# A change to a kernel

A Trainium2 kernel in raw Bass. Each change is traced through the code before it is run; then its result is given, and at the end why.

## The inputs

From the reference program:

~~~python
kernel_name = 'mk_vit_tower_d1_tok_img768_r4_45f281'
~~~

The reference program's inputs, by name, type and shape:

~~~text
x: float32 [32, 3, 64, 64]
L0_tok_W: float32 [192, 768]
L0_tok_b: float32 [192]
L0_attn_W_in: float32 [192, 768]
L0_attn_b_in: float32 [768]
L0_attn_conv_w: float32 [384, 1, 4]
L0_attn_conv_b: float32 [384]
L0_attn_W_x: float32 [384, 32]
L0_attn_b_x: float32 [32]
L0_attn_W_dt: float32 [384, 384]
L0_attn_b_dt: float32 [384]
L0_attn_W_out: float32 [384, 192]
L0_attn_b_out: float32 [192]
L0_ffn_ln1_w: float32 [192]
L0_ffn_ln1_b: float32 [192]
L0_ffn_ln2_w: float32 [192]
L0_ffn_ln2_b: float32 [192]
L0_ffn_attn_qkv_w: float32 [192, 576]
L0_ffn_attn_qkv_b: float32 [576]
L0_ffn_attn_proj_w: float32 [192, 192]
L0_ffn_attn_proj_b: float32 [192]
L0_ffn_w_g: float32 [192, 8]
L0_ffn_exp_fc_w: float32 [8, 192, 768]
L0_ffn_exp_fc_b: float32 [8, 1, 768]
L0_ffn_exp_proj_w: float32 [8, 768, 192]
L0_ffn_exp_proj_b: float32 [8, 1, 192]
~~~

## The kernel

This version passes the check below. Parts that the changes do not touch are left out, as marked.

~~~python
from contextlib import ExitStack
import numpy as np
import concourse.bass as bass
from concourse import mybir
from concourse.alu_op_type import AluOpType as ALU
F32 = mybir.dt.float32
BF16 = mybir.dt.bfloat16
I32 = mybir.dt.int32
ACT = mybir.ActivationFunctionType
AX_X = mybir.AxisListType.X
P = 128
B, T = 32, 16
N = B * T
NT = N // P
BT = P // T
D = 192
HALF = D // 2
PIX = 768
KP = PIX // P
PIECES = 6
INNER = 384
KI = INNER // P
S = 8
SS = S * S
TAPS = 4
HEADS, DH = 12, 16
HH = HEADS // 2
PAIR = 2 * DH
PAIRS = HALF // PAIR
U = 2
UB, UN = B // U, N // U
UT = NT // U
IP = P // PAIR
E, TOPK = 8, 2
CAP = 160
# ... lines 36 to 38 left out
QUAD = 4
REST = CAP - P
assert REST * QUAD == P
HB = 5
F = 768
KF = F // P
J = TOPK * NT
EPS = 1e-5
NEG = -1.0e30
ZERO = 256
WIN = INNER + S
PP_BIN, PP_CW, PP_CB, PP_FCB = 0, KI, KI + KI * TAPS, 2 * KI + KI * TAPS
PP_W = PP_FCB + E * KF
QP_L1W, QP_L1B, QP_L2W, QP_L2B, QP_QB, QP_KB, QP_W = 0, 2, 4, 6, 8, 10, 12
SP_DT, SP_C, SP_Z, SP_W = 0, 1, 2, 3
C_ID, C_TRI, C_ONE = 0, P, 2 * P
C_CM = 3 * P
C_TOKEN = C_CM + T
C_SLOT = C_TOKEN + NT * E * 3
C_BF = C_SLOT + CAP
C_HM = C_BF
C_BM = C_HM + 2
C_CHOICE = C_BM + 2
C_SEL = C_CHOICE + J * E
C_HALF = C_SEL + P
C_HOLE = C_HALF + 2 * NT
C_NHOLE = C_HOLE + E + E // QUAD
C_W = C_NHOLE + E + E // QUAD
PARTS = 3
NOWHERE = 1000.0
OUTPUTS = []
# ... lines 70 to 73 left out
SENT = len(OUTPUTS) - 2
WARM = (6, 22, 4, 8, 2, 20, 4, 12, 6, 3, 4, 4, 6, 6, 1)
IDLE0, IDLE1 = (5, 19, 27), (0, 7, 15, 23, 27)
O_BANK = ((7, 0, 3, 4), (1, 2, 5, 6))
H2_BANK = (5, 6, 7, 0)
PT_BANK = (5, 6, 6, 5)
X1_BANK = (7, 0, 3, 4)
def constants():
    c = np.zeros((P, C_W), np.float32)
    p = np.arange(P)
    c[:, C_ID:C_ID + P] = np.eye(P)
# ... lines 85 to 95 left out
    c[:, C_CHOICE:C_CHOICE + J * E] = np.tile(np.arange(E), J)
# ... lines 97 to 102 left out
def vit_block(nc, patches, tok_w, w_in, w_z, w_state, w_out, qkv_w, proj_w, gate_w, fc_w, pj_w,
              pp, qp, sp_par, rows, pj_b, consts, out):
    ctx = ExitStack()
    with ctx:
        def sb(name, shape, dt=F32):
            return ctx.enter_context(nc.sbuf_tensor(name, shape, dt))
        def sem(name):
            return ctx.enter_context(nc.semaphore(name))
        choice_out = nc.dram_tensor("choice_out", (J * P + SENT * P, D), F32).ap()
        bank = [ctx.enter_context(nc.psum_tensor(f"bank{i}", [P, 512], F32)) for i in range(8)]
# ... lines 113 to 129 left out
        pjw = sb("pjw", [P, E, KF, D])
        zeros = sb("zeros", [P, ZERO])
        h = sb("h", [P, NT, D])
        h2 = sb("h2", [P, NT, D])
# ... lines 134 to 157 left out
        top_score = sb("top_score", [HALF, 2 * UB])
        total = sb("total", [HALF, U, 2 * UB])
        prob = xc[0:HALF, 0:U, :]
        o_half = tokw[0:HALF, :, :].rearrange("p k d -> p (k d)")[:, 0:2 * N].rearrange(
            "p (u i n) -> p u i n", u=U, i=IP)
        oT = xT[:, :, :].rearrange("p c n -> p (c n)").rearrange("p (k i n) -> p k i n", k=2 * NT, i=IP)
        top = sb("top", [P, NT, 8])
        chosen = sb("chosen", [P, NT, 8], mybir.dt.uint32)
        hotb = sb("hotb", [P, J, E], BF16)
        gap = sb("gap", [P, NT])
        wgt = sb("wgt", [P, J])
        pos = sb("pos", [P, J, E])
        miss = sb("miss", [P, NT, E])
        place = sb("place", [P, NT, E])
        oh = sb("oh", [P, 2, NT, CAP], BF16)
        row_of = sb("row_of", [P, len(OUTPUTS), 4])
        put = sb("put", [P, SENT], I32)
        slot_token = sb("slot_token", [P, 2])
        in_tile = sb("in_tile", [P, 2, NT])
        slot_share = sb("slot_share", [P, 2])
        share = sb("share", [P, NT, QUAD])
        share2 = sb("share2", [P, NT, QUAD])
        share_part = sb("share_part", [P, PARTS, NT, QUAD], BF16)
        comb = xc[:, 0:2, :]
        bcw = sb("bcw", [P, KI])
        got = pat[:, 0:3, :].rearrange("p a b -> p (a b)").rearrange("p (j d) -> p j d", j=J)
        left = tokw[:, 0:NT, :]
        parts = pat[:, 3:KP, :].rearrange("p a b -> p (a b)").bitcast(BF16)[:, 0:PARTS * NT * D].rearrange(
            "p (n t d) -> p n t d", n=PARTS, t=NT)
        flat_conv = conv[:, :, :, :].rearrange("p x a b -> p (x a b)")
        xbT = flat_conv[0:HALF, len(OUTPUTS) * D:len(OUTPUTS) * D + 4 * CAP].rearrange("p (b c s) -> p b c s", b=2, c=2)
        y_rows = conv[:, :, :, :].rearrange("p x a b -> p (x a b)")[:, 0:len(OUTPUTS) * D].rearrange(
            "p (n d) -> p n d", d=D)
        token = cstb[:, C_TOKEN:C_TOKEN + NT * E * 3].rearrange("p (t e n) -> p t e n", t=NT, e=E)
        zeros_b = zeros[:].bitcast(BF16)
        ident = cst[:, C_ID:C_ID + P]
        hmask = cst[0:HALF, C_HM:C_HM + 2]
        bmask = cst[:, C_BM:C_BM + 2]
        in_tok = [sem(f"in_tok{i}") for i in range(PIECES)]
        in_cst, in_small, in_ssm, in_rows, in_attn, in_zero = (sem(n) for n in (
            "in_cst", "in_small", "in_ssm", "in_rows", "in_attn", "in_zero"))
        in_fc = [sem(f"in_fc{e}") for e in range(E)]
        in_pj = [sem(f"in_pj{e}") for e in range(E)]
        in_pjb = sem("in_pjb")
        zeros_ready, zero_rows = sem("zeros_ready"), sem("zero_rows")
        cstb_ready = sem("cstb_ready")
        tok_acc, ln_T, xz_acc, st_acc, ssm_acc, qk_acc, v_acc, s_acc, p_T, o_acc, x1_acc = (sem(n) for n in (
            "tok_acc", "ln_T", "xz_acc", "st_acc", "ssm_acc", "qk_acc", "v_acc", "s_acc", "p_T", "o_acc", "x1_acc"))
        lg_acc, pos_acc, xb_acc, fc_acc, pj_acc = (sem(n) for n in ("lg_acc", "pos_acc", "xb_acc", "fc_acc", "pj_acc"))
        ln_ready, xT_act, xT_dve, conv_in, conv_out, xc_ready, small_ready = (sem(n) for n in (
            "ln_ready", "xT_act", "xT_dve", "conv_in", "conv_out", "xc_ready", "small_ready"))
        sz_ready, xrep_ready, decay_ready, g_ready, hb_ready, h_ready = (sem(n) for n in (
            "sz_ready", "xrep_ready", "decay_ready", "g_ready", "hb_ready", "h_ready"))
        qx_act, qx_dve, kT_act, kT_dve, v_ready, shifted, exp_ready, prob_ready, px_act, px_dve, o_ready, oT_ready = (
            sem(n) for n in ("qx_act", "qx_dve", "kT_act", "kT_dve", "v_ready", "shifted", "exp_ready", "prob_ready",
                             "px_act", "px_dve", "o_ready", "oT_ready"))
        xpb_ready, h2_ready, base_ready, gap_ready, wgt_ready, hotb_ready, put_ready, oh_ready = (sem(n) for n in (
            "xpb_ready", "h2_ready", "base_ready", "gap_ready", "wgt_ready", "hotb_ready", "put_ready",
            "oh_ready"))
        part_act, part_pool, bcw_ready, token_ready = (sem(n) for n in ("part_act", "part_pool", "bcw_ready", "token_ready"))
        scattered, xbT_ready, hid_ready, y_ready, res_ready, stored = (
            sem(n) for n in ("scattered", "xbT_ready", "hid_ready", "y_ready", "res_ready", "stored"))
        gathered = [sem(f"gathered{t}") for t in range(NT)]
        dve_step, pool_step = sem("dve_step"), sem("pool_step")
        choice_added = sem("choice_added")
        share_ready, comb_ready, comb_acc = sem("share_ready"), sem("comb_ready"), sem("comb_acc")
        x1_ready, put_sum, stats_ready = sem("x1_ready"), sem("put_sum"), sem("stats_ready")
        var_ready, rstd_ready = sem("var_ready"), sem("rstd_ready")
        def pT(t):
            return bank[PT_BANK[t]][:, 0:D].rearrange("p (h q) -> p h q", h=HEADS)
        block = ctx.enter_context(nc.Block())
        @block.sync
        def _(sync):
            for i in range(PIECES):
                k = slice(i * KP // PIECES, (i + 1) * KP // PIECES)
                sync.dma_start(pat[:, k, :], patches[:, k, :]).then_inc(in_tok[i], 16)
            sync.dma_start(win[:], w_in).then_inc(in_ssm, 16)
            sync.dma_start(winz[:], w_z).then_inc(in_ssm, 16)
            sync.dma_start(wst[:], w_state).then_inc(in_ssm, 16)
            sync.dma_start(wout[:], w_out).then_inc(in_ssm, 16)
            sync.dma_start(qkvw[:], qkv_w).then_inc(in_attn, 16)
            sync.dma_start(projw[:], proj_w).then_inc(in_attn, 16)
            sync.dma_start(gatew[:], gate_w).then_inc(in_attn, 16)
            sync.wait_ge(zeros_ready, 1)
            sync.dma_start(choice_out[0:J * P, :].rearrange("(p n) d -> p (n d)", p=P).rearrange(
                "p (r z) -> p r z", z=ZERO), zeros[:].unsqueeze(1).to_broadcast([P, J * D // ZERO, ZERO])).then_inc(
                    zero_rows, 16)
            for e in range(E):
                sync.dma_start(fcw[:, e, :, :], fc_w[:, e, :, :]).then_inc(in_fc[e], 16)
                sync.dma_start(pjw[:, e, :, :], pj_w[:, e, :, :]).then_inc(in_pj[e], 16)
            sync.wait_ge(scattered, 16 * SENT)
            for t in range(NT):
                sync.dma_start(got[:, t:J:NT, :], choice_out[0:J * P, :].rearrange("(j p) d -> p j d", p=P)[
                    :, t:J:NT, :]).then_inc(gathered[t], 16)
            for t in range(NT):
                sync.wait_ge(res_ready, t + 1)
                sync.dma_start(out[t * P:(t + 1) * P, :], h2[:, t, :]).then_inc(stored, 16)
            sync.wait_ge(stored, 16 * NT)
        @block.gpsimd
        def _(pool):
            steps = [0]
            def step(ins):
                steps[0] += 1
                ins.then_inc(pool_step, 1)
                pool.wait_ge(pool_step, steps[0])
            nc.gpsimd.memset(zeros[:], 0.0).then_inc(zeros_ready, 1)
            def rstd_of(n):
                pool.wait_ge(var_ready, n)
                nc.gpsimd.tensor_tensor(rstd[:, 0:NT], ve[:, 0:NT], cst[:, C_HALF:C_HALF + NT],
                                        ALU.pow).then_inc(rstd_ready, 1)
            pool.wait_ge(in_cst, 16)
            rstd_of(1)
            pool.wait_ge(in_rows, 16)
            pool.wait_ge(ln_ready, NT)
            nc.gpsimd.tensor_tensor(h[:], h[:], row[:, 1:2, :].to_broadcast([P, NT, D]), ALU.add).then_inc(hb_ready, 1)
            rstd_of(2)
            step(nc.gpsimd.tensor_tensor(rstd[:, NT:2 * NT], ve[:, NT:2 * NT], cst[:, C_HALF:C_HALF + NT], ALU.pow))
            pool.wait_ge(h2_ready, NT)
            for t in range(NT):
                ins = nc.gpsimd.tensor_scalar(xp[:, t, :], h2[:, t, :], mv[:, t, 0:1], rstd[:, NT + t:NT + t + 1],
                                              ALU.subtract, ALU.mult)
            step(ins)
            nc.gpsimd.tensor_tensor(xp[:], xp[:], row[:, 3:4, :].to_broadcast([P, NT, D]), ALU.add).then_inc(xpb_ready, 1)
            rstd_of(3)
            pool.wait_ge(part_act, 1)
            nc.gpsimd.tensor_tensor(left, xh[:], parts[:, 0, :, :], ALU.subtract).then_inc(part_pool, 1)
            pool.wait_ge(part_act, 2)
            pool.wait_ge(part_pool, 1)
            nc.gpsimd.tensor_tensor(parts[:, 2, :, :], left, parts[:, 1, :, :], ALU.subtract).then_inc(part_pool, 1)
            nc.gpsimd.tensor_tensor(h2[:], h2[:], x1[:], ALU.add).then_inc(base_ready, 1)
            pool.wait_ge(zero_rows, 16)
            for n in range(SENT):
                pool.wait_ge(put_ready, n + 1)
                pool.wait_ge(y_ready, n + 1)
                nc.gpsimd.indirect_dma_start(
                    out=choice_out, out_offset=bass.IndirectOffsetOnAxis(ap=put[:, n:n + 1], axis=0),
                    in_=y_rows[:, n, :], in_offset=None).then_inc(scattered, 16)
        @block.scalar
        def _(act):
            for i in range(PIECES):
                k = slice(i * KP // PIECES, (i + 1) * KP // PIECES)
                act.dma_start(tokw[:, k, :], tok_w[:, k, :]).then_inc(in_tok[i], 16)
            act.dma_start(cst[:], consts).then_inc(in_cst, 16)
            act.dma_start(ppt[:], pp).then_inc(in_small, 16)
            act.dma_start(qpt[:], qp).then_inc(in_small, 16)
            act.dma_start(spt[:], sp_par).then_inc(in_small, 16)
            act.dma_start(row[:], rows.partition_broadcast(P)).then_inc(in_rows, 16)
            act.dma_start(pjb[:, 0:E, :], pj_b.partition_broadcast(P)).then_inc(in_pjb, 16)
            for e in range(E):
                j = e % QUAD
                act.dma_start(pjb[j * REST:(j + 1) * REST, E + e // QUAD, :],
                              pj_b[e, :].partition_broadcast(REST)).then_inc(in_pjb, 16)
            act.wait_ge(in_cst, 16)
            nc.scalar.activation(cstb[:], cst[:, 0:C_BF], ACT.Copy).then_inc(cstb_ready, 1)
            act.wait_ge(ln_T, 1)
            nc.scalar.activation(xT[:, 0, :], bank[4][0:HALF, :], ACT.Copy).then_inc(xT_act, 1)
            act.wait_ge(bcw_ready, 1)
            for m in range(KI):
                act.wait_ge(xz_acc, m + 1)
                nc.scalar.activation(conv[:, 0, m, :], bank[(6 + m) % 8][:], ACT.Identity,
                                     bias=ppt[:, PP_BIN + m:PP_BIN + m + 1]).then_inc(conv_in, 1)
                own = PP_CW + m * TAPS + TAPS - 1
                nc.scalar.activation(conv[:, 1, m, :], bank[(6 + m) % 8][:], ACT.Identity, scale=ppt[:, own:own + 1],
                                     bias=bcw[:, m:m + 1]).then_inc(conv_in, 1)
            act.wait_ge(xz_acc, KI + 1)
            nc.scalar.activation(sz[:], bank[1][0:SS, :], ACT.Silu, bias=spt[0:SS, SP_Z:SP_Z + 1]).then_inc(sz_ready, 1)
            for m in range(KI):
                act.wait_ge(conv_out, m + 1)
                nc.scalar.activation(xc[:, m, :], conv[:, 1, m, :], ACT.Silu,
                                     bias=ppt[:, PP_CB + m:PP_CB + m + 1]).then_inc(xc_ready, 1)
            act.wait_ge(st_acc, 1)
            nc.scalar.activation(xrep[SS:2 * SS, :], bank[4][SS:2 * SS, :], ACT.Copy).then_inc(xrep_ready, 1)
            act.wait_ge(st_acc, 2)
            act.wait_ge(small_ready, 2)
            nc.scalar.activation(decay[:], bank[2][0:SS, :], ACT.Sigmoid, scale=-1.0, bias=ndtb[:]).then_inc(decay_ready, 1)
            for t in range(NT):
                act.wait_ge(ssm_acc, t + 1)
                act.wait_ge(stats_ready, t + 1)
                nc.scalar.activation(h2[:, t, :], bank[H2_BANK[t]][:, 0:D], ACT.Copy).then_inc(h2_ready, 1)
            act.wait_ge(ln_T, 3)
            nc.scalar.activation(xT[:, 0, :], bank[1][0:HALF, :], ACT.Identity, scale=qpt[:, QP_L1W:QP_L1W + 1],
                                 bias=qpt[:, QP_L1B:QP_L1B + 1]).then_inc(xT_act, 1)
            act.wait_ge(qk_acc, 1)
            act.wait_ge(small_ready, 2)
            for a in range(2):
                nc.scalar.activation(qx[:, 0, :, a, :], bank[3][0:HALF, :].rearrange("p (b q) -> p b q", b=B),
                                     ACT.Identity, scale=hmask[:, a:a + 1], bias=qbm[:, a:a + 1]).then_inc(qx_act, 1)
            act.wait_ge(qk_acc, 4)
            nc.scalar.activation(kT[:, 1, :], bank[6][0:HALF, :], ACT.Identity,
                                 bias=qpt[:, QP_KB + 1:QP_KB + 2]).then_inc(kT_act, 1)
            def spread_probabilities(t):
                act.wait_ge(p_T, t + 1)
                for a in range(2):
                    nc.scalar.activation(px[:, t, :, a, :], pT(t), ACT.Copy, scale=bmask[:, a:a + 1]).then_inc(
                        px_act, 1)
            def outputs_of_even_heads(u):
                act.wait_ge(o_acc, u + 1)
                for i in range(IP):
                    nc.scalar.activation(o_half[:, u, i, :], bank[O_BANK[u][i]][0:HALF, 0:P], ACT.Copy,
                                         scale=bmask[0:HALF, 0:1]).then_inc(o_ready, 1)
            act.wait_ge(shifted, 1)
            nc.scalar.activation(prob[:, 0, :], prob[:, 0, :], ACT.Exp).then_inc(exp_ready, 1)
            for t in range(NT // U):
                spread_probabilities(t)
            act.wait_ge(shifted, 2)
            nc.scalar.activation(prob[:, 1, :], prob[:, 1, :], ACT.Exp).then_inc(exp_ready, 1)
            outputs_of_even_heads(0)
            spread_probabilities(NT - 1)
            outputs_of_even_heads(1)
            act.wait_ge(ln_T, 5)
            nc.scalar.activation(xT[:, 0, :], bank[1][0:HALF, :], ACT.Identity, scale=qpt[:, QP_L2W:QP_L2W + 1],
# ... lines 369 to 390 left out
        def _(pe):
            mm = nc.tensor.matmul
            def keep_warm(to, n):
                for _ in range(n):
                    mm(to[:], zeros_b[:, 0:P], zeros_b[:], start=True, stop=True)
            def transpose_halves(to, src, signal, ready):
                for c in range(2):
                    for t in range(NT):
                        if c == 0:
                            ready(t)
                        ins = nc.tensor.transpose(to[c][0:HALF, t * P:(t + 1) * P], src[:, t, c * HALF:(c + 1) * HALF],
                                                  ident)
                    ins.then_inc(signal, 1)
            def normalised(n):
                return lambda t: pe.wait_ge(ln_ready, n * NT + t + 1)
            pe.wait_ge(zeros_ready, 1)
            keep_warm(bank[7], WARM[0])
            for i in range(PIECES - 2):
# ... lines 409 to 455 left out
            def query_or_key(kind, c, k):
                at = kind * D + c * HALF
                ins = mm(bank[3 + 2 * kind + c][0:HALF, :], qkvw[:, k, at:at + HALF], xT[:, k, :],
                         start=(k == 0), stop=(k == 1))
                if k == 1:
                    ins.then_inc(qk_acc, 1)
            def values(t):
                for k in range(2):
                    ins = mm(bank[(7, 0)[t // 2]][:, (t % 2) * D:(t % 2 + 1) * D], xT[:, k, t * P:(t + 1) * P],
                             qkvw[:, k, 2 * D:3 * D], start=(k == 0), stop=(k == 1))
                ins.then_inc(v_acc, 1)
            def scores(c, b):
                u, at = b // UB, c * UN + b % UB * T
                for i in range(PAIRS):
                    r = slice(i * PAIR, (i + 1) * PAIR)
                    ins = mm(bank[1 + u][r, at:at + T], qx[r, c, b, :, :].rearrange("p h q -> p (h q)"),
                             kT[r, c, b * T:(b + 1) * T], start=False, stop=(c == 1 and b % UB == UB - 1),
                             skip_group_check=True, tile_position=(i * PAIR, i * PAIR))
                if c == 1 and b % UB == UB - 1:
                    ins.then_inc(s_acc, 1)
# ... lines 476 to 501 left out
            def transpose_probabilities(u):
                pe.wait_ge(prob_ready, u + 1)
                for t in range(u * UT, (u + 1) * UT):
                    for c in range(2):
                        at = c * UN + t % UT * P
                        ins = nc.tensor.transpose(bank[PT_BANK[t]][:, c * HALF:(c + 1) * HALF], prob[:, u, at:at + P],
                                                  ident[0:HALF, 0:HALF])
                    ins.then_inc(p_T, 1)
# ... lines 510 to 528 left out
            def project_attention(u):
                pe.wait_ge(oT_ready, IP * (u + 1))
                for t in range(u * UT, (u + 1) * UT):
                    for k in range(2):
                        ins = mm(bank[X1_BANK[t]][:, 0:D], oT[:, 2 * t + k, :, :].rearrange("p i n -> p (i n)"), projw[:, k, :],
                                 start=(k == 0), stop=(k == 1))
                    ins.then_inc(x1_acc, 1)
# ... lines 536 to 577 left out
                for c in range(2):
                    for part in range(PARTS):
                        for t in range(NT):
                            ins = mm(to[0:HALF, c * CAP:(c + 1) * CAP], parts[:, part, t, c * HALF:(c + 1) * HALF],
                                     oh[:, e % 2, t, :], start=(part == 0 and t == 0),
                                     stop=(part == PARTS - 1 and t == NT - 1))
                j = e % QUAD
                at = 2 * CAP
                for t in range(NT):
                    mm(to[:, at:at + 3], oh[:, e % 2, t, 0:P], token[:, t, e, :], start=(t == 0), stop=(t == NT - 1))
                for t in range(NT):
                    ins = mm(to[j * REST:(j + 1) * REST, at + 4:at + 7], oh[:, e % 2, t, P:CAP], token[:, t, e, :],
                             start=(t == 0), stop=(t == NT - 1), tile_position=(0, j * REST))
                if e >= E - QUAD:
                    for t in range(NT):
                        ins = mm(to[j * REST:(j + 1) * REST, at + 12:at + 12 + PARTS], oh[:, e % 2, t, P:CAP],
                                 share_part[:, :, t, j], start=(t == 0), stop=(t == NT - 1),
                                 tile_position=(0, j * REST))
                if e == E - 1:
                    for t in range(NT):
                        ins = mm(to[:, at + 8:at + 8 + PARTS], oh[:, e % 2, t, 0:P], share_part[:, :, t, j],
                                 start=(t == 0), stop=(t == NT - 1))
                ins.then_inc(xb_acc, 1)
            def hidden(e):
                pe.wait_ge(xbT_ready, 2 * (e + 1))
                pe.wait_ge(in_fc[e], 16)
                if e >= 2:
                    pe.wait_ge(hid_ready, KF * (e - 1))
                for f in range(KF):
                    to = bank[2 * (e % 2) + f // (KF // 2)][:, f % (KF // 2) * CAP:(f % (KF // 2) + 1) * CAP]
                    for c in range(2):
                        ins = mm(to, fcw[:, e, c, f * P:(f + 1) * P], xbT[:, e % 2, c, :], start=(c == 0), stop=(c == 1))
                    if f % (KF // 2) == KF // 2 - 1:
                        ins.then_inc(fc_acc, 1)
            def project(n):
                first_e, last_e = OUTPUTS[n]
                to = bank[(4, 7)[n % 2]]
                for e in range(first_e, last_e + 1):
                    pe.wait_ge(in_pj[e], 16)
                if n >= 2:
                    pe.wait_ge(y_ready, n - 1)
                for f in range(KF):
                    pe.wait_ge(hid_ready, KF * last_e + f + 1)
                    if first_e == last_e:
                        ins = mm(to[:, 0:D], hid[:, first_e % HB, f, 0:P], pjw[:, first_e, f, :],
                                 start=(f == 0), stop=(f == KF - 1))
                    else:
                        for j in range(QUAD):
                            e = first_e + j
                            ins = mm(to[j * REST:(j + 1) * REST, 0:D], hid[:, e % HB, f, P:CAP], pjw[:, e, f, :],
                                     start=(f == 0), stop=(f == KF - 1), tile_position=(0, j * REST))
                ins.then_inc(pj_acc, 1)
            pe.wait_ge(token_ready, 1)
            dispatch(0)
            dispatch(1)
            for e in range(E):
                hidden(e)
                if e + 2 < E:
                    dispatch(e + 2)
                for n, (_, last_e) in enumerate(OUTPUTS):
                    if last_e == e:
                        project(n)
            pe.wait_ge(comb_ready, 2)
            for n in range(2):
                pe.wait_ge(y_ready, SENT + n + 1)
                for t in range(NT):
                    ins = mm(bank[t][:, 0:D], comb[:, n, t * P:(t + 1) * P], y_rows[:, SENT + n, :],
                             start=(n == 0), stop=(n == 1))
                    if n == 1:
                        ins.then_inc(comb_acc, 1)
        @block.vector
        def _(dve):
            V = nc.vector
            steps, sums = [0], [0]
            def step(ins):
                steps[0] += 1
                ins.then_inc(dve_step, 1)
                dve.wait_ge(dve_step, steps[0])
            norms = [0]
            def layer_norm(src, to, both=False, added=None, summed=None, copied=None):
                for t in range(NT):
                    if added:
                        added(t)
                    ins = V.bn_stats(st[:, t, :], summed(t) if summed else src[:, t, :])
                    if summed:
                        ins.then_inc(stats_ready, 1)
                if not summed:
                    step(ins)
                else:
                    dve.wait_ge(stats_ready, NT)
                for t in range(NT):
                    ins = V.bn_aggr(mv[:, t, :], st[:, t, :])
                step(ins)
                if both:
                    V.tensor_scalar(ve[:, 0:NT], mv[:, :, 1], 1.0 + EPS, EPS * EPS, ALU.mult, ALU.add)
                    V.tensor_scalar(ve[:, NT:2 * NT], mv[:, :, 1], EPS, None, ALU.add).then_inc(var_ready, 1)
                else:
                    V.tensor_scalar(ve[:, 0:NT], mv[:, :, 1], EPS, None, ALU.add).then_inc(var_ready, 1)
                norms[0] += 1
                if copied:
                    copied()
                dve.wait_ge(rstd_ready, norms[0])
                for t in range(NT):
                    V.tensor_scalar(to[:, t, :], src[:, t, :], mv[:, t, 0:1], rstd[:, t:t + 1],
                                    ALU.subtract, ALU.mult).then_inc(ln_ready, 1)
            dve.wait_ge(in_rows, 16)
            def add_b(t):
                dve.wait_ge(tok_acc, t + 1)
                V.tensor_tensor(h[:, t, :], bank[t][:, 0:D], row[:, 0, :], ALU.add).then_inc(h_ready, 1)
                dve.wait_ge(h_ready, t + 1)
            layer_norm(h, xh, added=add_b)
            dve.wait_ge(in_small, 48)
            dve.wait_ge(in_cst, 16)
            V.tensor_scalar(ndtb[:], spt[0:SS, SP_DT:SP_DT + 1], -1.0, None, ALU.mult).then_inc(small_ready, 1)
            cw = ppt[:, PP_CW:PP_CW + KI * TAPS].rearrange("p (m s) -> p m s", m=KI)[:, :, TAPS - 1]
            V.tensor_tensor(bcw[:], ppt[:, PP_BIN:PP_BIN + KI], cw, ALU.mult).then_inc(bcw_ready, 1)
            dve.wait_ge(ln_T, 2)
            V.tensor_copy(xT[:, 1, :], bank[5][0:HALF, :]).then_inc(xT_dve, 1)
            V.tensor_scalar(qbm[:], hmask, qpt[:, QP_QB:QP_QB + 1], None, ALU.mult).then_inc(small_ready, 1)
            for m in range(KI):
                dve.wait_ge(conv_in, 2 * (m + 1))
                tap = PP_CW + m * TAPS
                xv = conv[:, 0, m, :].rearrange("p (b t) -> p b t", b=B)
                sv = conv[:, 1, m, :].rearrange("p (b t) -> p b t", b=B)
                for s in range(1, TAPS):
                    ins = V.scalar_tensor_tensor(sv[:, :, s:T], xv[:, :, 0:T - s], ppt[:, tap + TAPS - 1 - s:tap + TAPS - s],
                                                 sv[:, :, s:T], ALU.mult, ALU.add)
                    if s < TAPS - 1:
                        step(ins)
                ins.then_inc(conv_out, 1)
            dve.wait_ge(xrep_ready, 1)
            dve.wait_ge(st_acc, 2)
            V.scalar_tensor_tensor(bx[:], bank[2][SS:2 * SS, :], spt[SS:2 * SS, SP_DT:SP_DT + 1], xrep[SS:2 * SS, :],
                                   ALU.add, ALU.mult)
            dve.wait_ge(decay_ready, 1)
            step(V.memset(decay[:].rearrange("p (b t) -> p b t", b=B)[:, :, 0:1], 0.0))
            step(V.tensor_tensor_scan(hs, decay[:], bx[:], 0.0, ALU.mult, ALU.add))
            dve.wait_ge(st_acc, 3)
            dve.wait_ge(sz_ready, 1)
            step(V.scalar_tensor_tensor(cz[:], bank[3][0:SS, :], spt[0:SS, SP_C:SP_C + 1], sz[:], ALU.add, ALU.mult))
            V.tensor_tensor(cz[:], hs, cz[:], ALU.mult).then_inc(g_ready, 1)
            layer_norm(h2, xh, both=True, added=lambda t: dve.wait_ge(ssm_acc, t + 1),
                       summed=lambda t: bank[H2_BANK[t]][:, 0:D], copied=lambda: dve.wait_ge(h2_ready, NT))
            dve.wait_ge(ln_T, 4)
            V.tensor_scalar(xT[:, 1, :], bank[2][0:HALF, :], qpt[:, QP_L1W + 1:QP_L1W + 2], qpt[:, QP_L1B + 1:QP_L1B + 2],
                            ALU.mult, ALU.add).then_inc(xT_dve, 1)
            dve.wait_ge(qk_acc, 2)
            V.tensor_scalar(kT[:, 0, :], bank[5][0:HALF, :], qpt[:, QP_KB:QP_KB + 1], None, ALU.add).then_inc(kT_dve, 1)
            dve.wait_ge(qk_acc, 3)
            for a in range(2):
                V.tensor_scalar(qx[:, 1, :, a, :], bank[4][0:HALF, :].rearrange("p (b q) -> p b q", b=B),
                                qpt[:, QP_QB + 1:QP_QB + 2], hmask[:, a:a + 1], ALU.add, ALU.mult).then_inc(qx_dve, 1)
            def copy_values(g):
                dve.wait_ge(v_acc, 2 * g + 2)
                V.tensor_tensor(v[:, 2 * g:2 * g + 2, :], bank[(7, 0)[g]][:, 0:2 * D].rearrange(
                    "p (t d) -> p t d", t=2), row[:, 2:3, :].to_broadcast([P, 2, D]), ALU.add).then_inc(v_ready, 1)
            def shift(u):
                dve.wait_ge(s_acc, u + 1)
                scores = bank[1 + u][0:HALF, :].rearrange("p (b k) -> p b k", k=T)
                step(V.tensor_reduce(top_score[:], scores, AX_X, ALU.max))
                V.tensor_tensor(prob[:, u, :].rearrange("p (b k) -> p b k", k=T), scores,
                                top_score[:].unsqueeze(2).to_broadcast([HALF, 2 * UB, T]), ALU.subtract).then_inc(
                                    shifted, 1)
            def normalise(u):
                dve.wait_ge(exp_ready, u + 1)
                weights = prob[:, u, :].rearrange("p (b k) -> p b k", k=T)
                step(V.tensor_reduce(total[:, u, :], weights, AX_X, ALU.add))
                step(V.reciprocal(total[:, u, :], total[:, u, :]))
                V.tensor_tensor(weights, weights, total[:, u, :].unsqueeze(2).to_broadcast([HALF, 2 * UB, T]),
                                ALU.mult).then_inc(prob_ready, 1)
            def outputs_of_odd_heads(u):
                for i in range(IP):
                    dve.wait_ge(o_ready, IP * u + i + 1)
                    V.scalar_tensor_tensor(oT[:, u * 2 * UT:(u + 1) * 2 * UT, i, :],
                                           bank[O_BANK[u][i]][0:HALF, P:2 * P].rearrange("p (k n) -> p k n", k=2 * UT),
                                           bmask[0:HALF, 1:2],
                                           o_half[:, u, i, :].rearrange("p (k n) -> p k n", k=2 * UT), ALU.mult, ALU.add).then_inc(oT_ready, 1)
            copy_values(0)
            shift(0)
            copy_values(1)
            normalise(0)
            shift(1)
            normalise(1)
            outputs_of_odd_heads(0)
            dve.wait_ge(p_T, NT - 1)
            V.tensor_tensor(px[:, NT - 2, :, :, :],
                            pT(NT - 2).unsqueeze(2).to_broadcast([P, HEADS, 2, T]),
                            bmask.unsqueeze(1).unsqueeze(3).to_broadcast([P, HEADS, 2, T]), ALU.mult).then_inc(px_dve, 1)
            outputs_of_odd_heads(1)
            dve.wait_ge(xpb_ready, 1)
            def add_attention(t):
                dve.wait_ge(x1_acc, t + 1)
                V.tensor_tensor(x1[:, t, :], bank[X1_BANK[t]][:, 0:D], xp[:, t, :], ALU.add).then_inc(x1_ready, 1)
                dve.wait_ge(x1_ready, t + 1)
            layer_norm(x1, xh, added=add_attention)
            dve.wait_ge(ln_T, 6)
            V.tensor_scalar(xT[:, 1, :], bank[2][0:HALF, :], qpt[:, QP_L2W + 1:QP_L2W + 2], qpt[:, QP_L2B + 1:QP_L2B + 2],
                            ALU.mult, ALU.add).then_inc(xT_dve, 1)
            dve.wait_ge(lg_acc, 1)
            for t in range(NT):
                ins = V.max(top[:, t, :], bank[3][:, t * E:(t + 1) * E])
            step(ins)
            for t in range(NT):
                ins = V.max_index(chosen[:, t, :], top[:, t, :], bank[3][:, t * E:(t + 1) * E])
            step(ins)
            for k in range(TOPK):
                ins = V.tensor_tensor(hotb[:, k * NT:(k + 1) * NT, :],
                                      cst[:, C_CHOICE:C_CHOICE + NT * E].rearrange("p (t e) -> p t e", t=NT),
                                      chosen[:, :, k:k + 1].to_broadcast([P, NT, E]), ALU.is_equal)
            ins.then_inc(hotb_ready, 1)
            V.tensor_tensor(gap[:], top[:, :, 0], top[:, :, 1], ALU.subtract).then_inc(gap_ready, 1)
            dve.wait_ge(hotb_ready, 1)
            V.scalar_tensor_tensor(token[:, :, :, 2], hotb[:, NT:J, :], float(N), token[:, :, :, 2],
                                   ALU.mult, ALU.add).then_inc(token_ready, 1)
            step(V.tensor_tensor(miss[:], hotb[:, 0:NT, :], hotb[:, NT:J, :], ALU.add))
            step(V.tensor_scalar(miss[:], miss[:], -NOWHERE, NOWHERE, ALU.mult, ALU.add))
            dve.wait_ge(pos_acc, 1)
            step(V.tensor_tensor(pos[:], bank[4][:, 0:J * E].rearrange("p (j e) -> p j e", j=J), hotb[:], ALU.mult))
            step(V.tensor_tensor(place[:], pos[:, 0:NT, :], pos[:, NT:J, :], ALU.add))
            step(V.tensor_tensor(place[:], place[:], miss[:], ALU.add))
            def one_hot(e):
                if e >= 2:
                    dve.wait_ge(xb_acc, e - 1)
                for t in range(NT):
                    V.tensor_scalar(oh[:, e % 2, t, :], cstb[:, C_SLOT:C_SLOT + CAP], place[:, t, e:e + 1], None,
                                    ALU.is_equal).then_inc(oh_ready, 1)
            def affine(e):
                dve.wait_ge(xb_acc, e + 1)
                if e >= 2:
                    dve.wait_ge(fc_acc, 2 * (e - 1))
                for c in range(2):
                    V.tensor_scalar(xbT[:, e % 2, c, :], bank[5 + e % 2][0:HALF, c * CAP:(c + 1) * CAP],
                                    qpt[:, QP_L2W + c:QP_L2W + c + 1], qpt[:, QP_L2B + c:QP_L2B + c + 1],
                                    ALU.mult, ALU.add).then_inc(xbT_ready, 1)
            def rows_of_slots(e):
                j = e % QUAD
                to = bank[5 + e % 2]
                for n, r, at in ((OUTPUTS.index((e, e)), slice(0, P), 2 * CAP),
                                 (OUTPUTS.index((e - j, e - j + QUAD - 1)), slice(j * REST, (j + 1) * REST), 2 * CAP + 4)):
                    if n >= SENT:
                        V.tensor_reduce(slot_share[r, n - SENT:n - SENT + 1],
                                        to[r, at + 8:at + 8 + PARTS], AX_X, ALU.add)
                    V.tensor_copy(row_of[r, n, 0:3], to[r, at:at + 3]).then_inc(put_sum, 1)
                    sums[0] += 1
                    dve.wait_ge(put_sum, sums[0])
                    step(V.scalar_tensor_tensor(row_of[r, n, 3:4], row_of[r, n, 1:2], cst[r, C_NHOLE + n:C_NHOLE + n + 1],
                                                row_of[r, n, 0:1], ALU.mult, ALU.add))
                    if n < SENT:
                        ins = V.scalar_tensor_tensor(put[r, n:n + 1], row_of[r, n, 2:3], cst[r, C_HOLE + n:C_HOLE + n + 1],
                                                     row_of[r, n, 3:4], ALU.add, ALU.add)
                        if r.stop - r.start == P or j == QUAD - 1:
                            ins.then_inc(put_ready, 1)
                    else:
                        step(V.scalar_tensor_tensor(slot_token[r, n - SENT:n - SENT + 1], row_of[r, n, 2:3],
                                                    cst[r, C_HOLE + n:C_HOLE + n + 1], row_of[r, n, 3:4],
                                                    ALU.add, ALU.add))
            def slots_by_token(n):
                step(V.tensor_scalar(row_of[:, SENT + n, 0:1], slot_token[:, n:n + 1], float(N), -float(N),
                                     ALU.is_ge, ALU.mult))
                step(V.tensor_tensor(slot_token[:, n:n + 1], slot_token[:, n:n + 1], row_of[:, SENT + n, 0:1], ALU.add))
                for t in range(NT):
                    ins = V.tensor_scalar(in_tile[:, n, t:t + 1], slot_token[:, n:n + 1], -float(t * P), None, ALU.add)
                step(ins)
                for t in range(NT):
                    ins = V.tensor_scalar(comb[:, n, t * P:(t + 1) * P], cst[:, C_SLOT:C_SLOT + P], in_tile[:, n, t:t + 1],
                                          slot_share[:, n:n + 1], ALU.is_equal, ALU.mult)
                ins.then_inc(comb_ready, 1)
            def split_shares():
                dve.wait_ge(wgt_ready, 2)
                for k, to in enumerate((share, share2)):
                    ins = V.tensor_tensor(to[:], hotb[:, k * NT:(k + 1) * NT, E - QUAD:E],
                                          wgt[:, k * NT:(k + 1) * NT].unsqueeze(2).to_broadcast([P, NT, QUAD]), ALU.mult)
                step(ins)
                step(V.tensor_tensor(share[:], share[:], share2[:], ALU.add))
                for part in range(PARTS - 1):
                    step(V.tensor_copy(share_part[:, part, :, :], share[:]))
                    step(V.tensor_tensor(share[:], share[:], share_part[:, part, :, :], ALU.subtract))
                V.tensor_copy(share_part[:, PARTS - 1, :, :], share[:]).then_inc(share_ready, 1)
            def outputs(n):
                dve.wait_ge(pj_acc, n + 1)
                first_e, last_e = OUTPUTS[n]
                own = first_e if first_e == last_e else E + first_e // QUAD
                V.tensor_tensor(y_rows[:, n, :], bank[(4, 7)[n % 2]][:, 0:D], pjb[:, own, :], ALU.add).then_inc(y_ready, 1)
            one_hot(0)
            one_hot(1)
            affine(0)
            one_hot(2)
            rows_of_slots(0)
            affine(1)
            rows_of_slots(1)
            split_shares()
            dve.wait_ge(in_pjb, 16 * (E + 1))
            for e in range(E - 1):
                if 0 < e < E - 2:
                    one_hot(e + 2)
                for n, (_, last_e) in enumerate(OUTPUTS):
                    if last_e == e - 1:
                        outputs(n)
                if e + 2 < E:
                    affine(e + 2)
                    rows_of_slots(e + 2)
            for n in range(2):
                slots_by_token(n)
            for n, (_, last_e) in enumerate(OUTPUTS):
                if last_e == E - 2:
                    outputs(n)
            dve.wait_ge(base_ready, 1)
            outputs(SENT)
            def add_choice(k, t):
                if k == 0:
                    dve.wait_ge(gathered[t], 16)
                else:
                    dve.wait_ge(choice_added, t + 1)
                V.scalar_tensor_tensor(h2[:, t, :], got[:, k * NT + t, :], wgt[:, k * NT + t:k * NT + t + 1], h2[:, t, :],
                                       ALU.mult, ALU.add).then_inc(choice_added, 1)
            for t in range(NT):
                add_choice(0, t)
            for t in range(NT - 1):
                add_choice(1, t)
            outputs(SENT + 1)
            add_choice(1, NT - 1)
            for t in range(NT):
                dve.wait_ge(choice_added, NT + t + 1)
                dve.wait_ge(comb_acc, t + 1)
                V.tensor_tensor(h2[:, t, :], bank[t][:, 0:D], h2[:, t, :], ALU.add).then_inc(res_ready, 1)
def kernel(x, L0_tok_W, L0_tok_b, L0_attn_W_in, L0_attn_b_in, L0_attn_conv_w, L0_attn_conv_b, L0_attn_W_x,
           L0_attn_b_x, L0_attn_W_dt, L0_attn_b_dt, L0_attn_W_out, L0_attn_b_out, L0_ffn_ln1_w, L0_ffn_ln1_b,
           L0_ffn_ln2_w, L0_ffn_ln2_b, L0_ffn_attn_qkv_w, L0_ffn_attn_qkv_b, L0_ffn_attn_proj_w,
           L0_ffn_attn_proj_b, L0_ffn_w_g, L0_ffn_exp_fc_w, L0_ffn_exp_fc_b, L0_ffn_exp_proj_w,
           L0_ffn_exp_proj_b):
    import concourse.bacc as bacc
    from concourse.bass_utils import run_bass_kernel_spmd
    def a(v):
        return np.asarray(v)
    def halves(w):
        return a(w).reshape(2, HALF, -1).transpose(1, 0, 2)
    def chunks(w):
        w = a(w)
        return w.reshape(w.shape[0] // P, P, -1).transpose(1, 0, 2)
    def by_j(w):
        return np.tile(w, S)
    def by_i(w):
        return np.repeat(w, S, axis=-1)
    side = x.shape[-1] // 4
    patches = a(x).reshape(B, 3, 4, side, 4, side).transpose(3, 5, 1, 0, 2, 4).reshape(PIX, N)
    b_dt, b_x, b_in = a(L0_attn_b_dt), a(L0_attn_b_x), a(L0_attn_b_in)
    w_x, qkv_b = a(L0_attn_W_x), a(L0_ffn_attn_qkv_b)
    pp = np.concatenate([
        b_in[:INNER].reshape(KI, P).T,
        a(L0_attn_conv_w).reshape(KI, P, TAPS).transpose(1, 0, 2).reshape(P, KI * TAPS),
        a(L0_attn_conv_b).reshape(KI, P).T,
        a(L0_ffn_exp_fc_b).reshape(E, KF, P).transpose(2, 0, 1).reshape(P, E * KF)], axis=1)
    qp = np.concatenate([a(v).reshape(2, HALF).T for v in (
        L0_ffn_ln1_w, L0_ffn_ln1_b, L0_ffn_ln2_w, L0_ffn_ln2_b, qkv_b[:D], qkv_b[D:2 * D])], axis=1)
    state_b = np.stack([
        np.concatenate([by_j(b_dt[:S]), by_j(b_x[2 * S:3 * S])]),
        np.concatenate([by_j(b_x[3 * S:4 * S])] * 2),
        np.concatenate([by_i(b_in[INNER:WIN])] * 2)], axis=1)
    data = {
        "patches": patches.reshape(KP, P, N).transpose(1, 0, 2),
        "tok_w": chunks(a(L0_tok_W).T),
        "w_in": halves(a(L0_attn_W_in)[:, :INNER]),
        "w_z": halves(by_i(a(L0_attn_W_in)[:, INNER:WIN])),
        "w_state": chunks(np.concatenate([by_j(a(L0_attn_W_dt)[:, :S]), by_j(w_x[:, 2 * S:3 * S]),
                                          by_j(w_x[:, 3 * S:4 * S])], axis=1)),
        "w_out": np.repeat(a(L0_attn_W_out)[:S], S, axis=0),
        "qkv_w": halves(L0_ffn_attn_qkv_w),
        "proj_w": halves(L0_ffn_attn_proj_w),
        "gate_w": halves(L0_ffn_w_g),
        "fc_w": a(L0_ffn_exp_fc_w).reshape(E, 2, HALF, F).transpose(2, 0, 1, 3),
        "pj_w": a(L0_ffn_exp_proj_w).reshape(E, KF, P, D).transpose(2, 0, 1, 3),
        "pp": pp,
        "qp": qp,
        "sp_par": state_b,
        "rows": np.stack([a(L0_tok_b), a(L0_attn_b_out), qkv_b[2 * D:], a(L0_ffn_attn_proj_b)]),
        "pj_b": a(L0_ffn_exp_proj_b).reshape(E, D),
        "consts": constants(),
    }
    nc = bacc.Bacc("TRN2", target_bir_lowering=False, num_devices=1)
    arrays, args = {}, []
    for name, v in data.items():
        v = np.ascontiguousarray(v)
        arrays[f"in_{name}"] = v
        args.append(nc.dram_tensor(f"in_{name}", v.shape, mybir.dt.from_np(v.dtype), kind="ExternalInput").ap())
    args.append(nc.dram_tensor("out_0_dram", (N, D), F32, kind="ExternalOutput").ap())
    vit_block(nc, *args)
    r = run_bass_kernel_spmd(nc, [arrays], core_ids=[0])
    return r.results[0]["out_0_dram"].reshape(B, T, D)
~~~

## The check

Each version is built for the chip and then run in the instruction-level simulator with its race detector on. The run must end, and the outputs must be finite and agree with the reference within bounds. A version can fail by a data race, a semaphore race, a deadlock, NaN or inf, wrong values, a read of memory that it has not written, or a refusal by the build. The simulator fills memory that was never written with NaN and refuses most reads of bytes that still belong to an earlier tile.

## Change 1, to the kernel above

~~~diff
--- before.py
+++ after.py
@@ -260,7 +260,6 @@
                 steps[0] += 1
                 ins.then_inc(pool_step, 1)
                 pool.wait_ge(pool_step, steps[0])
-            nc.gpsimd.memset(zeros[:], 0.0).then_inc(zeros_ready, 1)
             def rstd_of(n):
                 pool.wait_ge(var_ready, n)
                 nc.gpsimd.tensor_tensor(rstd[:, 0:NT], ve[:, 0:NT], cst[:, C_HALF:C_HALF + NT],
@@ -680,6 +679,7 @@
                 for t in range(NT):
                     V.tensor_scalar(to[:, t, :], src[:, t, :], mv[:, t, 0:1], rstd[:, t:t + 1],
                                     ALU.subtract, ALU.mult).then_inc(ln_ready, 1)
+            V.memset(zeros[:], 0.0).then_inc(zeros_ready, 1)
             dve.wait_ge(in_rows, 16)
             def add_b(t):
                 dve.wait_ge(tok_acc, t + 1)
@@ -895,7 +895,8 @@
             for t in range(NT - 1):
                 add_choice(1, t)
             outputs(SENT + 1)
-            add_choice(1, NT - 1)
+            for t in range(NT - 3, NT):
+                add_choice(1, t)
             for t in range(NT):
                 dve.wait_ge(choice_added, NT + t + 1)
                 dve.wait_ge(comb_acc, t + 1)
~~~

### Trace

1. Hunks in order.
   - Hunk 1 removes `nc.gpsimd.memset(zeros[:], 0.0).then_inc(zeros_ready, 1)` from the Pool stream.
   - Hunk 2 puts the same memset with the same increment on Vector, before `dve.wait_ge(in_rows, 16)`. It touches `zeros` [128, 256] F32 and semaphore `zeros_ready`.
   - Hunk 3 replaces the single `add_choice(1, NT - 1)` after `outputs(SENT + 1)` by `for t in range(NT - 3, NT): add_choice(1, t)`. It touches `h2`, `got`, `wgt` and `choice_added`.

2. Constants: B*T = 512, so N = 512 and NT = 4. With TOPK = 2, J = 8. `range(NT - 3, NT)` is t = 1, 2, 3. The unchanged loop before it, `range(NT - 1)`, is t = 0, 1, 2.

3. Is `zeros` written before each printed read? The readers are the sync DMA, behind `sync.wait_ge(zeros_ready, 1)`, and the matmuls in `keep_warm`, behind `pe.wait_ge(zeros_ready, 1)`. `zeros_b` is a bitcast of the same bytes. There is still one increment, from 0 to 1, and both waits ask for 1. The lines left out may hold other warm-up matmuls, but these come later on the PE queue than its wait.

4. Could the memset be held back on Vector? The lines ahead of it are function definitions and Python lists, so nothing is issued before it and it waits on nothing. An fp32 memset into SBUF is legal on Vector. The next Vector write goes to `h`, behind `in_rows` and `tok_acc`. PE can therefore start, and no cycle forms.

5. Did the removed Pool memset carry any order for Pool? It was not wrapped in `step`, so `steps[0]` is unaffected. Pool's first instruction after it waits on `in_cst` and `var_ready` and does not read `zeros`. The later `pool.wait_ge(zero_rows, 16)` is fed by the sync DMA and remains. Hunks 1 and 2 close here.

6. Trace of `choice_added` in hunk 3. The four `add_choice(0, t)` bring it to 1, 2, 3, 4 as they complete. `add_choice(1, 0)`, `(1, 1)` and `(1, 2)` give 5, 6, 7. After `outputs(SENT + 1)` the new loop issues t = 1, 2, 3, giving 8, 9, 10.

7. Values: for t = 1 the instruction `h2[:, 1, :] = got[:, 5, :] * wgt[:, 5:6] + h2[:, 1, :]` now executes at increment 6 and again at increment 8. For t = 2, `got[:, 6, :]` is added at 7 and 9. Tiles 0 and 3 get one addition each. The second-choice contribution is thus doubled for tokens 128 to 383. Wherever that expert's output went through DRAM, `got` is nonzero and the result is wrong. No line subtracts it again.

8. Is the repeated add ordered after the earlier one? Its wait in the k = 1 branch is `dve.wait_ge(choice_added, t + 1)`, so 2 for t = 1. That covers the k = 0 write, increment 2, not the write of increment 6 to the same `h2[:, 1, :]`. Between them stand `add_choice(1, 2)` and `outputs(SENT + 1)`, whose wait is on `pj_acc`. PE's last `project` depends on `y_ready` from an output two places earlier, issued before these adds, so it carries no news of increment 6. The Trainium skill's Vector page says that the per-instruction DRAIN does not make a same-engine read after write safe without a semaphore. An intervening instruction was measured to hide staleness, but that is no recorded ordering for a detector.

9. The final loop: `dve.wait_ge(choice_added, NT + t + 1)` asks for 5, 6, 7, 8. For t = 1 the last writer is now increment 8 while the wait asks for 6. For t = 2 the writer is 9 and the wait asks for 7. For t = 3 the writer is 10, issued directly before the loop, and the wait asks for 8. Could `comb_acc` cover them? PE's combine waits on `y_ready` up to SENT + 2, raised by `outputs(SENT + 1)`, which is issued before increments 8, 9 and 10. It covers none of them. In the old stream, increment 8 belonged to t = 3 and each wait matched its write exactly.

10. Could the semaphore itself be racy or stall? All increments come from Vector in one sequence, every target is at most 8 of 10, and nothing hangs. `stored` and `res_ready` keep their counts.

11. Ranking: two faults follow from hunk 3. The unordered read after write on `h2[:, 1, :]`, first at the repeated add and again in the final loop, occurs while the program runs and does not depend on a schedule. The doubled contribution is equally certain but appears only when the outputs are compared at the end. With the race detector on, the forecast is a data race on `h2`, ahead of wrong values.

Verdict before the run: it fails with a data race (chance of passing: 2 in 100).

### Result

The version failed with a data race.

~~~text
RaceCondition: Single-core race (core 0)
READ(h2) without proper synchronization with prior op WRITE(h2) which is DVE instruction #254, but this READ is only synchronized with DVE instructions through #251.
Prior Instruction I-1974 : DVE TensorScalarPtr wait:S[choice_added]>=2 out=[dt.float32@h2_set+192:[[768, 128], [1, 192]]] in=[dt.float32@pat_set+960:[[3072, 128], [1, 192]], dt.float32@wgt_set+5:[[8, 128], [1, 1]], dt.float32@h2_set+192:[[768, 128], [1, 192]]] op0=AluOpType.mult reverse0=False op1=AluOpType.add reverse1=False apply_transpose=False is_tensor_scalar_addr=False is_scalar_tensor_tensor=True is_tensor_tensor_scan=False negate_second_output=False  update:S[choice_added]++1
Current Instruction I-1980 : DVE TensorScalarPtr wait:S[choice_added]>=2 out=[dt.float32@h2_set+192:[[768, 128], [1, 192]]] in=[dt.float32@pat_set+960:[[3072, 128], [1, 192]], dt.float32@wgt_set+5:[[8, 128], [1, 1]], dt.float32@h2_set+192:[[768, 128], [1, 192]]] op0=AluOpType.mult reverse0=False op1=AluOpType.add reverse1=False apply_transpose=False is_tensor_scalar_addr=False is_scalar_tensor_tensor=True is_tensor_tensor_scan=False negate_second_output=False  update:S[choice_added]++1
~~~

## Why change 1 failed

Another version passed the same check. Against the failing version:

~~~diff
--- before.py
+++ after.py
@@ -892,7 +892,7 @@
                                        ALU.mult, ALU.add).then_inc(choice_added, 1)
             for t in range(NT):
                 add_choice(0, t)
-            for t in range(NT - 1):
+            for t in range(NT - 3):
                 add_choice(1, t)
             outputs(SENT + 1)
             for t in range(NT - 3, NT):
~~~

After change 1, the loop `for t in range(NT - 1)` covers t = 0, 1, 2, and the loop after `outputs(SENT + 1)` covers t = 1, 2, 3. Tiles 1 and 2 therefore get `add_choice(1, t)` twice. For t = 1 the first call is increment 6 of `choice_added` and the second is increment 8. Both wait only for `choice_added` >= 2, which covers the k = 0 add, not increment 6.

The message names this pair: I-1974 and I-1980 have the same operands, `h2_set+192` (tile 1), `pat_set+960` (5 * 192) and `wgt_set+5`. The deciding rule is the message's: a read needs synchronization with the prior write, even on one engine; here that is a wait or an explicit drain. The skill's Vector page agrees that DRAIN does not give this.

The repair's `range(NT - 3)` leaves t = 0 alone in the first loop. Each tile then gets its second choice once, as increments 5 to 8, matching the final waits `NT + t + 1`. This cures the fault. The kernel before change 1 was protected by the single `add_choice(1, NT - 1)`.

A chip would be harmed: the code adds the second choice twice for tiles 1 and 2 (not run). Staleness at the reported pair is less likely, because the page measured that one intervening Vector instruction removes it, and two stand here.

The trace in hindsight. The forecast was right. Step 8 decided it: the wait of 2 covers increment 2, while the earlier write to the same tile is increment 6. The operands in the message confirm it. Steps 6 and 9 recount correctly: increments 8, 9 and 10 go to tiles 1, 2 and 3, against final waits of 6, 7 and 8. The result bears out the statement of step 8 that intervening Vector instructions are no order for the detector. The second fault, the doubled contribution of step 7, is absent from the passing version, where every tile is added once. That version keeps the Vector memset, so its pass also supports steps 3 to 5 in the simulator. Step 3 touches left-out PE lines, but rests on the printed wait.

To carry over. When a loop is split or its bounds move around another instruction, list the indices of both parts together and check that each occurs once. Then match each accumulating write's increment number to the wait of the next access to that tile.
